# A change to a kernel

A Trainium2 kernel in raw Bass. Each change is traced through the code before it is run; then its result is given, and at the end why.

## The inputs

The reference program's inputs, by name, type and shape:

~~~text
L0_attn_hidden_states: float32 [4, 1024, 256]
L0_attn_Wq: float32 [256, 256]
L0_attn_bq: float32 [256]
L0_attn_Wk: float32 [256, 256]
L0_attn_bk: float32 [256]
L0_attn_Wv: float32 [256, 256]
L0_attn_bv: float32 [256]
L0_attn_Wo: float32 [256, 256]
L0_attn_bo: float32 [256]
L0_attn_emb_rel_k: float32 [1, 9, 16]
L0_attn_emb_rel_v: float32 [1, 9, 16]
L0_ffn_gate_w: float32 [256, 8]
L0_ffn_gate_b: float32 [8]
L0_ffn_w1: float32 [8, 256, 1024]
L0_ffn_w3: float32 [8, 256, 1024]
L0_ffn_w2: float32 [8, 1024, 256]
~~~

## The kernel

This version passes the check below. Parts that the changes do not touch are left out, as marked.

~~~python
import concourse.bass as bass
from concourse import mybir
from contextlib import ExitStack
F32 = mybir.dt.float32
BF16 = mybir.dt.bfloat16
ALU = mybir.AluOpType
ACT = mybir.ActivationFunctionType
AX = mybir.AxisListType
P = 128
NB, L, E = 4, 1024, 256
H, D = 16, 16
T = NB * L
NT = T // P
TB = L // P
KC = E // P
CH = 512
NC = T // CH
CT = CH // P
W = 4
NM = 2 * W + 1
HG = 4
NG = NB * H // HG
# ... lines 23 to 25 left out
BW = P + 2 * W
X = 8
F = 1024
FC = F // P
TS = 2 * P
NS = 2 * T // TS + X - 1
# ... lines 32 to 36 left out
def after(eng, sem, value):
    if not (isinstance(value, int) and value <= 0):
        eng.wait_ge(sem, value)
def scratch(nc):
    def dram(name, shape, dt):
        return nc.dram_tensor(name, shape, dt, kind="Internal").ap()
# ... lines 43 to 55 left out
        def sb(name, shape, dt=F32):
            return ctx.enter_context(nc.sbuf_tensor("a_" + name, shape, dt))
        def ps(name, shape, dt=F32):
            return ctx.enter_context(nc.psum_tensor("a_" + name, shape, dt))
        def sem(name):
            return ctx.enter_context(nc.semaphore("a_" + name))
# ... lines 62 to 70 left out
        xt = sb("xt", [P, CT, E])
# ... lines 72 to 79 left out
        part = [sb(f"part{i}", [P, 2 * KC, CH], BF16) for i in range(3)]
# ... lines 81 to 87 left out
        w_in, const_ok, x_in = sem("w_in"), sem("const_ok"), sem("x_in")
# ... lines 89 to 95 left out
        x_v = x.rearrange("(n i p) e -> n p i e", p=P, i=CT)
# ... lines 97 to 174 left out
                    def link(ins, k):
                        ins.then_inc(dchain, 1)
                        dve.wait_ge(dchain, n * STEPS + k)
# ... lines 178 to 270 left out
                            last = nc.tensor.transpose(pT[:, k, i * P:(i + 1) * P], xn[:, i, k * P:(k + 1) * P], c["ident"][:])
# ... lines 272 to 305 left out
def band_scores(nc, c, dr, band, bmax):
    with ExitStack() as ctx:
        def sb(name, shape, dt=F32):
            return ctx.enter_context(nc.sbuf_tensor("b_" + name, shape, dt))
        def sem(name):
            return ctx.enter_context(nc.semaphore("b_" + name))
        BUF = 2
        q = sb("q", [P, BUF, E])
        ks = sb("ks", [P, BUF, NM * E])
        prod = sb("prod", [P, BUF, NM, H, D])
        dot = sb("dot", [P, BUF, NM * H])
        q_in = [sem(f"q_in{i}") for i in range(BUF)]
        mul_ok, sum_ok, chain = sem("mul_ok"), sem("sum_ok"), sem("chain")
        q_v = dr["q"].rearrange("(n p) e -> n p e", p=P)
        def windows(n):
            v = dr["k"][0:T, :].rearrange("(n p) e -> n p e", p=P)[n]
            return bass.AP(v.tensor, v.offset, [[E, P], [1, NM * E]])
        with nc.Block() as block:
            @block.sync
            def _(sp):
                def load(t, u):
                    sp.dma_start(q[:, u, :], q_v[t]).then_inc(q_in[u], 16)
                    sp.dma_start(ks[:, u, :], windows(t)).then_inc(q_in[u], 16)
                for u in range(BUF):
                    load(u, u)
                with sp.Fori(0, NT // BUF - 1) as r:
                    for u in range(BUF):
                        sp.wait_ge(mul_ok, BUF * r + u + 1)
                        load(BUF * r + BUF + u, u)
            @block.gpsimd
            def _(pool):
                with pool.Fori(0, NT // BUF) as r:
                    for u in range(BUF):
                        pool.wait_ge(q_in[u], 32 * r + 32)
                        pool.wait_ge(sum_ok, BUF * r)
                        nc.gpsimd.tensor_tensor(
                            prod[:, u].rearrange("p m h d -> p m (h d)"), ks[:, u, :].rearrange("p (m e) -> p m e", m=NM),
                            q[:, u:u + 1, :].broadcast_to([P, NM, E]), ALU.mult).then_inc(mul_ok, 1)
# ... lines 344 to 356 left out
def attention(nc, c, dr, bmax, neg, oa, dst, zero_out):
# ... lines 358 to 360 left out
    with ExitStack() as ctx:
        def sb(name, shape, dt=F32):
            return ctx.enter_context(nc.sbuf_tensor("t_" + name, shape, dt))
        def ps(name, shape, dt=F32):
            return ctx.enter_context(nc.psum_tensor("t_" + name, shape, dt))
        def sem(name):
            return ctx.enter_context(nc.semaphore("t_" + name))
        def sems(name):
            return [sem(f"{name}{i}") for i in range(2)]
# ... lines 370 to 389 left out
        s1_ok, mx_ok, chain, mparts_ok, mt_ps_ok, mt_ok, m_in = (
            sem("s1_ok"), sem("mx_ok"), sem("chain"), sem("mparts_ok"), sem("mt_ps_ok"), sem("mt_ok"), sem("m_in"))
        s2_ok, exp_ok, pv_ok, ot_ok, otT_ok, oa_ok = (
            sem("s2_ok"), sem("exp_ok"), sem("pv_ok"), sem("ot_ok"), sem("otT_ok"), sem("oa_ok"))
# ... lines 394 to 403 left out
        with nc.Block() as block:
            @block.sync
            def _(sp):
                def load1(g, u):
                    for dst, src in ((q1, sq), (k1, sk)):
                        sp.dma_start(dst[0:ROWS, u], src[g]).then_inc(in1[u], 16)
                def load2(g, b, gg, u):
                    for dst, src in ((q2, sq), (k2, sk)):
                        sp.dma_start(dst[0:ROWS, u], src[g]).then_inc(in2[u], 16)
# ... lines 413 to 421 left out
                sp.dma_start(xn[:], dr["xn"].rearrange("(n p) e -> p n e", p=P)).then_inc(xn_in, 16)
                maximum(0, 0)
                load2(1, 0, 1, 1)
                def step(g, b2, g2, u, more1=True, more2=True):
                    if more1:
                        sp.wait_ge(s1_ok, XS * (g + 2))
                        load1(g + 3, 1 - u)
                    maximum(g + 1, 1 - u)
                    if more2:
                        sp.wait_ge(pv_ok, 2 * TB * (g + 1))
                        load2(g + 2, b2, g2, u)
# ... lines 433 to 445 left out
            def _(pool):
                for u in range(2):
                    nc.gpsimd.memset(k2[ROWS:ROWS + MROWS, u], 1.0).then_inc(ones_ok, 1)
                pool.wait_ge(zero_out, 16 * N_ZERO)
                pool.wait_ge(xn_in, 16)
                for t in range(NT):
                    for k in range(2):
                        nc.gpsimd.indirect_dma_start(
                            out=dr["xs"], out_offset=bass.IndirectOffsetOnAxis(ap=dst[:, t, k:k + 1], axis=0),
                            in_=xn[:, t, :], in_offset=None).then_inc(sent, 16)
                pool.wait_ge(sent, 32 * NT)
# ... lines 457 to 494 left out
                        last = nc.tensor.transpose(misc[:, i * P:(i + 1) * P], ot[:, i * P:(i + 1) * P], c["ident"][:])
# ... lines 496 to 537 left out
            def _(dve):
# ... lines 539 to 541 left out
                def maxima(b, v):
                    def link(ins, k):
                        ins.then_inc(chain, 1)
                        dve.wait_ge(chain, g * CHAIN + k)
                    g, u = NG // NB * b + v, v % 2
                    for n in range(XS):
                        dve.wait_ge(s1_ok, g * XS + n + 1)
                        nc.vector.reduce_max(mx[:, n // (2 * TB), n // 2 % TB, n % 2:n % 2 + 1],
                                             s1[:, turn(u, n, XS), :], AX.X).then_inc(mx_ok, 1)
# ... lines 551 to 556 left out
                    nc.vector.tensor_tensor(neg_v[:, b, v], mparts[:, 0], mparts[:, 1], ALU.add).then_inc(mparts_ok, 1)
# ... lines 558 to 568 left out
            def _(act):
                def copy_sums(g, half):
                    act.wait_ge(pv_ok, 2 * TB * g + TB * (half + 1))
                    after(act, otT_ok, 2 * g + half)
                    nc.scalar.copy(ot[:], po[:]).then_inc(ot_ok, 1)
                oa_v = oa[:].rearrange("p (b s i) (g h) v -> p b s g i h v", i=CT, s=2, h=HG)
                def keep_rows(b, v, half):
                    act.wait_ge(otT_ok, 2 * (NG // NB * b + v) + half + 1)
                    nc.scalar.copy(oa_v[:, b, half, v],
                                   misc[:].rearrange("p (i h v) -> p i h v", h=HG, v=VW)[:, :, :, 0:D + 1]).then_inc(oa_ok, 1)
                def exps(b, v, before=None):
                    g, u = NG // NB * b + v, v % 2
                    for n in range(XS):
                        k = n // HG
                        act.wait_ge(s2_ok, g * XS + n + 1)
                        if n % HG == 0:
                            after(act, pv_ok, freed(g, u, k, 2 * TB))
                        nc.scalar.activation(pr[:, turn(u, k, 2 * TB), n % HG], s2[:, turn(u, n, XS)], ACT.Exp).then_inc(exp_ok, 1)
                        if n == 3 and before:
                            copy_sums(g - 1, 1)
                        if n == 16 and before:
                            keep_rows(*before, 1)
                        if n == 36:
                            copy_sums(g, 0)
                        if n == 48:
                            keep_rows(b, v, 0)
                final = NG // NB - 1
                exps(0, 0)
                for v in range(1, final + 1):
                    exps(0, v, (0, v - 1))
                with act.Fori(1, NB) as b:
                    exps(b, 0, (b - 1, final))
                    for v in range(1, final + 1):
# ... lines 602 to 817 stand in the diff
        def sb(name, shape, dt=F32):
            return ctx.enter_context(nc.sbuf_tensor("r_" + name, shape, dt))
        def sem(name):
            return ctx.enter_context(nc.semaphore("r_" + name))
        KMAX = T // TS
        iota_e = sb("iota_e", [P, X])
        iota_k = sb("iota_k", [P, KMAX])
        iota_s = sb("iota_s", [1, NS])
        iota_i = sb("iota_i", [P, NS], I32)
        tri = sb("tri", [P, P], BF16)
# ... lines 828 to 831 left out
        first = sb("first", [P, 2, NT])
# ... lines 833 to 841 left out
        slots = sb("slots", [P, X])
# ... lines 843 to 845 left out
        pick = sb("pick", [P, 2, NT, X])
# ... lines 847 to 851 left out
        made, chain, gap_ok, eg_ok, chosen_ok, count_ok, dst_ok = (
            sem("made"), sem("chain"), sem("gap_ok"), sem("eg_ok"), sem("chosen_ok"), sem("count_ok"), sem("dst_ok"))
# ... lines 854 to 858 left out
        with nc.Block() as block:
            @block.sync
            def _(sp):
                sp.wait_ge(made, CONST)
                v = dr["xs"].rearrange("(z p r) e -> z p (r e)", p=P, r=6)
                for i in range(N_ZERO):
                    sp.dma_start(v[i], zero[:]).then_inc(zero_out, 16)
            @block.gpsimd
            def _(pool):
                count = [0]
                def then(ins):
                    count[0] += 1
                    ins.then_inc(made, 1)
# ... lines 872 to 882 left out
            def _(dve):
                count = [0]
                def then(ins):
                    count[0] += 1
                    ins.then_inc(chain, 1)
                    dve.wait_ge(chain, count[0])
# ... lines 889 to 901 left out
                nc.vector.tensor_tensor(chosen[:], hot[:, 0], hot[:, 1], ALU.add).then_inc(chosen_ok, 1)
# ... lines 903 to 910 left out
                a, step = 0, 1
                while step < NT:
                    then(nc.vector.tensor_copy(scan[:, 1 - a, 0:step, :], scan[:, a, 0:step, :]))
                    then(nc.vector.tensor_tensor(scan[:, 1 - a, step:, :], scan[:, a, step:, :], scan[:, a, 0:NT - step, :], ALU.add))
                    a, step = 1 - a, 2 * step
# ... lines 916 to 919 left out
                b, step = 0, 1
                while step < X:
                    then(nc.vector.tensor_copy(ends[:, 1 - b, 0:step], ends[:, b, 0:step]))
                    then(nc.vector.tensor_tensor(ends[:, 1 - b, step:], ends[:, b, step:], ends[:, b, 0:X - step], ALU.add))
                    b, step = 1 - b, 2 * step
# ... lines 925 to 928 left out
                then(nc.vector.tensor_tensor(place[:], place[:], over_n(start[:]), ALU.add))
                for k in range(2):
                    then(nc.vector.tensor_tensor(pick[:, k], hot[:, k], place[:], ALU.mult))
                    then(nc.vector.tensor_reduce(where[:, k, :], pick[:, k], AX.X, ALU.add))
                then(nc.vector.tensor_tensor(past[:], iota_s[:].rearrange("p (s o) -> p s o", o=1).broadcast_to([1, NS, X]),
                                             ends[0:1, b, :].rearrange("p (o e) -> p o e", o=1).broadcast_to([1, NS, X]), ALU.is_ge))
                then(nc.vector.tensor_reduce(tab[:], past[:], AX.X, ALU.add))
                then(nc.vector.tensor_scalar_min(tab[:], tab[:], float(X - 1)))
                then(nc.vector.tensor_copy(table[:], tab[:]))
                nc.vector.tensor_copy(dst[:], where[:].rearrange("p k n -> p n k")).then_inc(dst_ok, 1)
            @block.scalar
            def _(act):
                act.wait_ge(gap_ok, 1)
                nc.scalar.activation(eg[:], gap[:], ACT.Exp).then_inc(eg_ok, 1)
            @block.tensor
            def _(pe):
                pe.wait_ge(made, CONST)
# ... lines 946 to 952 stand in the diff
        def ps(name, shape, dt=F32):
            return ctx.enter_context(nc.psum_tensor("e_" + name, shape, dt))
        def sem(name):
            return ctx.enter_context(nc.semaphore("e_" + name))
        def sems(name):
# ... lines 958 to 964 stand in the diff
        xr = sb("xr", [P, 2, ST, E])
        xT = sb("xT", [P, 2, KC, TS])
# ... lines 967 to 973 stand in the diff
        xt_ps, xt_ok, a_ok, g_ok, h_ok, y_ps, y_ok = (
# ... lines 975 to 1025 stand in the diff
                                                    start=(k == 0), stop=(k == KC - 1))
                    last.then_inc(a_ok, 1)
                def outputs(s, u, f):
                    pe.wait_ge(h_ok, s * FC + f + 1)
                    if f == 0:
                        after(pe, y_ok, s)
                    for i in range(ST):
                        last = nc.tensor.matmul(py[:, i, 0:E], hT[:, u, f, i * P:(i + 1) * P], w2s[:, u, f, :],
# ... lines 1034 to 1042 stand in the diff
                        hidden(s, u, f)
                        if f >= LAG:
                            outputs(s, u, f - LAG)
                        elif not first:
# ... lines 1047 to 1086 stand in the diff
    with ExitStack() as ctx:
        def sb(name, shape, dt=F32):
            return ctx.enter_context(nc.sbuf_tensor("c_" + name, shape, dt))
        def sem(name):
            return ctx.enter_context(nc.semaphore("c_" + name))
        BUF = 4
        y = sb("y", [P, BUF, 2, E])
        half = sb("half", [P, BUF, E])
        o = sb("o", [P, BUF, E])
        y_in, part_ok, o_ok, o_out = (
            [sem(f"y_in{i}") for i in range(BUF)], sem("part_ok"), sem("o_ok"), [sem(f"o_out{i}") for i in range(BUF)])
        out_v = out.rearrange("(n p) e -> n p e", p=P)
        with nc.Block() as block:
            @block.gpsimd
            def _(pool):
                for t in range(NT):
                    u = t % BUF
                    after(pool, o_ok, t - BUF + 1)
                    for k in range(2):
                        nc.gpsimd.indirect_dma_start(
                            out=y[:, u, k, :], out_offset=None, in_=dr["ys"],
                            in_offset=bass.IndirectOffsetOnAxis(ap=dst[:, t, k:k + 1], axis=0)).then_inc(y_in[u], 16)
            @block.vector
            def _(dve):
                with dve.Fori(0, NT // BUF) as r:
                    for u in range(BUF):
# ... lines 1113 to 1115 left out
                        nc.vector.scalar_tensor_tensor(out=half[:, u, :], in0=y[:, u, 0, :], scalar=gates[:, t, 0:1],
                                                       in1=res[:, t, :], op0=ALU.mult, op1=ALU.add).then_inc(part_ok, 1)
                        dve.wait_ge(part_ok, t + 1)
                        nc.vector.scalar_tensor_tensor(out=o[:, u, :], in0=y[:, u, 1, :], scalar=gates[:, t, 1:2],
                                                       in1=half[:, u, :], op0=ALU.mult, op1=ALU.add).then_inc(o_ok, 1)
            @block.sync
            def _(sp):
                with sp.Fori(0, NT // BUF) as r:
                    for u in range(BUF):
                        t = BUF * r + u
                        sp.wait_ge(o_ok, t + 1)
                        sp.dma_start(out_v[t], o[:, u, :]).then_inc(o_out[u], 16)
                for u in range(BUF):
                    sp.wait_ge(o_out[u], 16 * NT // BUF)
def constants(nc, c):
    with ExitStack() as ctx:
        made = ctx.enter_context(nc.semaphore("const_made"))
        with nc.Block() as block:
            @block.gpsimd
            def _(pool):
                count = [0]
                def then(ins):
                    count[0] += 1
                    ins.then_inc(made, 1)
# ... lines 1140 to 1145 left out
                then(nc.gpsimd.affine_select(out=c["far"][:], in_=c["far"][:], compare_op=ALU.is_ge, fill=0.0, base=0,
                                             pattern=[[1, BW]], channel_multiplier=-1))
                then(nc.gpsimd.affine_select(out=c["far"][:], in_=c["far"][:], compare_op=ALU.is_ge, fill=0.0, base=2 * W,
                                             pattern=[[-1, BW]], channel_multiplier=1))
                then(nc.gpsimd.memset(c["edge"][:], 0.0))
                first = c["edge"][:].rearrange("p (b i) m -> p b i m", i=TB)[:, :, 0, :]
                final = c["edge"][:].rearrange("p (b i) m -> p b i m", i=TB)[:, :, TB - 1, :]
                then(nc.gpsimd.affine_select(out=first, in_=first, compare_op=ALU.is_ge, fill=FAR, base=-W,
                                             pattern=[[0, NB], [1, NM]], channel_multiplier=1))
                then(nc.gpsimd.affine_select(out=final, in_=final, compare_op=ALU.is_ge, fill=FAR, base=P - 1 + W,
                                             pattern=[[0, NB], [-1, NM]], channel_multiplier=-1))
def build(nc, x, Wq, bq, Wk, bk, Wv, bv, Wo, bo, rel_k, rel_v, gate_w, gate_b, w1, w3, w2, out, stages=9):
    with ExitStack() as ctx:
        def sb(name, shape, dt=F32):
            return ctx.enter_context(nc.sbuf_tensor(name, shape, dt))
        c = dict(ident=sb("ident", [P, P]), ident16=sb("ident16", [P, P], BF16), far=sb("far", [P, BW], BF16),
                 edge=sb("edge", [P, NT, NM]))
# ... lines 1163 to 1165 left out
        dr = scratch(nc)
        band = sb("band", [P, NT, NM, H])
        neg = sb("neg", [P, NT, H])
        oa = sb("oa", [P, NT, H, D + 1])
        dst = sb("dst", [P, NT, 2], mybir.dt.int32)
        gates = sb("gates", [P, NT, 2])
        table = sb("table", [1, NS], mybir.dt.int32)
        constants(nc, c)
        with ExitStack() as early:
            def sb_early(name, shape, dt=F32):
                return early.enter_context(nc.sbuf_tensor(name, shape, dt))
            bmax = sb_early("bmax", [P, NT, H])
            logits = sb_early("logits", [P, NT, X])
            norm_and_project(nc, c, dr, x, Wq, bq, Wk, bk, Wv, bv, rel_k, gate_w, gate_b, band, logits)
            if stages < 2: return
            zero = sb_early("zero", [P, 6 * E])
            zero_out = early.enter_context(nc.semaphore("zero_out"))
            route(nc, c, dr, logits, dst, gates, table, zero, zero_out)
            if stages == 2: return
# ... lines 1185 to 1197 stand in the diff
def kernel(**inputs):
    import numpy as _np
    import concourse.bacc as _bacc
    from concourse.bass_utils import run_bass_kernel_spmd as _run
    nc = _bacc.Bacc("TRN2", target_bir_lowering=False, num_devices=1)
    arrays, args = {}, []
    for name in _INS:
        a = _np.ascontiguousarray(inputs[name])
        arrays[f"in_{name}_dram"] = a
        args.append(nc.dram_tensor(f"in_{name}_dram", a.shape, mybir.dt.from_np(a.dtype), kind="ExternalInput").ap())
    args.append(nc.dram_tensor("out_0_dram", (NB, L, E), F32, kind="ExternalOutput").ap())
# ... lines 1209 to 1211 left out
~~~

## The check

Each version is built for the chip and then run in the instruction-level simulator with its race detector on. The run must end, and the outputs must be finite and agree with the reference within bounds. A version can fail by a data race, a semaphore race, a deadlock, NaN or inf, wrong values, a read of memory that it has not written, or a refusal by the build. The simulator fills memory that was never written with NaN and refuses most reads of bytes that still belong to an earlier tile.

## Change 1, to the kernel above

~~~diff
--- before.py
+++ after.py
@@ -602,216 +602,6 @@
                         exps(b, v, (b, v - 1))
                 copy_sums(NG - 1, 1)
                 keep_rows(NB - 1, final, 1)
-def finish(nc, c, dr, x, Wo, bo, rel_v, band, neg, oa, res):
-    with ExitStack() as ctx:
-        def sb(name, shape, dt=F32):
-            return ctx.enter_context(nc.sbuf_tensor("f_" + name, shape, dt))
-        def ps(name, shape, dt=F32):
-            return ctx.enter_context(nc.psum_tensor("f_" + name, shape, dt))
-        def sem(name):
-            return ctx.enter_context(nc.semaphore("f_" + name))
-        M0 = P // H
-        R1 = (NM - M0) * H
-        wo = sb("wo", [P, KC, E])
-        bob = sb("bob", [P, E])
-        rv = sb("rv", [P, 2, D])
-        pick = sb("pick", [P, H, M0])
-        hsel = sb("hsel", [P, H])
-        rvm = sb("rvm", [P, 2, H, D])
-        vs = sb("vs", [P, 2, NM, E])
-        xt = sb("xt", [P, 2, E])
-        bs = sb("bs", [P, 2, NM * H])
-        e = sb("e", [P, 2, NM * H])
-        prod = sb("prod", [P, 2, NM, E])
-        eT0 = sb("eT0", [P, 2, P])
-        eT1 = sb("eT1", [R1, 2, P])
-        es = sb("es", [P, H])
-        z = sb("z", [P, H])
-        rz = sb("rz", [P, H])
-        o1 = sb("o1", [P, E])
-        o2 = sb("o2", [P, E])
-        o3 = sb("o3", [P, E])
-        on = sb("on", [P, 2, E])
-        onT = sb("onT", [P, 2, KC, P])
-        y = sb("y", [P, E])
-        pe_t = ps("pe_t", [P, CH])
-        prv = ps("prv", [P, CH])
-        pon = ps("pon", [P, CH])
-        py = ps("py", [P, CH])
-        w_in, set_ok, v_in = sem("w_in"), sem("set_ok"), [sem(f"v_in{i}") for i in range(2)]
-        bs_ok, e_ok, prod_ok, et_ps_ok, et_ok, rv_ok = (
-            sem("bs_ok"), sem("e_ok"), sem("prod_ok"), sem("et_ps_ok"), sem("et_ok"), sem("rv_ok"))
-        chain, on_ok, on_ps_ok, ont_ok, y_ok, res_ok = (
-            sem("chain"), sem("on_ok"), sem("on_ps_ok"), sem("ont_ok"), sem("y_ok"), sem("res_ok"))
-        x_v = x.rearrange("(n p) e -> n p e", p=P)
-        def windows(n):
-            v = dr["v"][0:T, :].rearrange("(n p) e -> n p e", p=P)[n]
-            return bass.AP(v.tensor, v.offset, [[E, P], [1, NM * E]])
-        with nc.Block() as block:
-            @block.sync
-            def _(sp):
-                sp.dma_start(wo[:], Wo.rearrange("(k p) e -> p k e", p=P)).then_inc(w_in, 16)
-                sp.dma_start(bob[:], bo.rearrange("(o e) -> o e", o=1).broadcast_to([P, E])).then_inc(w_in, 16)
-                for m in range(NM):
-                    r = m % M0 * H
-                    sp.dma_start(rv[r:r + H, m // M0, :], rel_v[0, m:m + 1, :].broadcast_to([H, D])).then_inc(w_in, 16)
-                def load(t, u):
-                    sp.dma_start(vs[:, u].rearrange("p m e -> p (m e)"), windows(t)).then_inc(v_in[u], 16)
-                    sp.dma_start(xt[:, u, :], x_v[t]).then_inc(v_in[u], 16)
-                load(0, 0)
-                load(1, 1)
-                with sp.Fori(0, NT // 2 - 1) as r:
-                    for u in range(2):
-                        sp.wait_ge(res_ok, 2 * r + u + 1)
-                        load(2 * r + 2 + u, u)
-            @block.gpsimd
-            def _(pool):
-                nc.gpsimd.memset(pick[:], 0.0).then_inc(set_ok, 1)
-                pool.wait_ge(set_ok, 1)
-                nc.gpsimd.affine_select(out=pick[:], in_=pick[:], compare_op=ALU.not_equal, fill=1.0, base=0,
-                                        pattern=[[-1, H], [-H, M0]], channel_multiplier=1).then_inc(set_ok, 1)
-                with pool.Fori(0, NT // 2) as r:
-                    for u in range(2):
-                        t = 2 * r + u
-                        pool.wait_ge(e_ok, t + 1)
-                        pool.wait_ge(v_in[u], 32 * r + 32)
-                        pool.wait_ge(on_ok, 2 * r)
-                        nc.gpsimd.tensor_tensor(
-                            prod[:, u].rearrange("p m (h d) -> p (m h) d", d=D),
-                            vs[:, u].rearrange("p m (h d) -> p (m h) d", d=D),
-                            e[:, u, :].rearrange("p (q o) -> p q o", o=1).broadcast_to([P, NM * H, D]),
-                            ALU.mult).then_inc(prod_ok, 1)
-            @block.vector
-            def _(dve):
-                dve.wait_ge(set_ok, 2)
-                nc.vector.tensor_reduce(hsel[:], pick[:], AX.X, ALU.add).then_inc(chain, 1)
-                dve.wait_ge(chain, 1)
-                dve.wait_ge(w_in, 16 * (2 + NM))
-                for k, rows in ((0, P), (1, R1)):
-                    last = nc.vector.tensor_tensor(
-                        rvm[0:rows, k], rv[0:rows, k, :].rearrange("p (o d) -> p o d", o=1).broadcast_to([rows, H, D]),
-                        hsel[0:rows, :].rearrange("p (h o) -> p h o", o=1).broadcast_to([rows, H, D]), ALU.mult)
-                last.then_inc(chain, 1)
-                BASE, STEPS = 2, 6
-                def shifted(t, u):
-                    nc.vector.tensor_tensor(bs[:, u, :].rearrange("p (m h) -> p m h", h=H), band[:, t],
-                                            neg[:, t].rearrange("p (o h) -> p o h", o=1).broadcast_to([P, NM, H]), ALU.add).then_inc(bs_ok, 1)
-                def rows(t, u, r):
-                    def link(ins, k):
-                        ins.then_inc(chain, 1)
-                        dve.wait_ge(chain, t * STEPS + BASE + k)
-                    dve.wait_ge(prod_ok, t + 1)
-                    nc.vector.tensor_reduce(es[:], e[:, u, :].rearrange("p (m h) -> p h m", h=H), AX.X, ALU.add).then_inc(chain, 1)
-                    nc.vector.tensor_reduce(o1[:], prod[:, u].rearrange("p m e -> p e m"), AX.X, ALU.add).then_inc(chain, 1)
-                    dve.wait_ge(chain, t * STEPS + BASE + 2)
-                    nc.vector.tensor_tensor(z[:], es[:], oa[:, t, :, D], ALU.add).then_inc(chain, 1)
-                    nc.vector.tensor_tensor(o2[:].rearrange("p (h d) -> p h d", d=D), o1[:].rearrange("p (h d) -> p h d", d=D),
-                                            oa[:, t, :, 0:D], ALU.add).then_inc(chain, 1)
-                    dve.wait_ge(chain, t * STEPS + BASE + 4)
-                    nc.vector.reciprocal(rz[:], z[:]).then_inc(chain, 1)
-                    dve.wait_ge(rv_ok, t + 1)
-                    nc.vector.tensor_tensor(o3[:], o2[:], prv[:, 0:E], ALU.add).then_inc(chain, 1)
-                    dve.wait_ge(chain, t * STEPS + BASE + 6)
-                    nc.vector.tensor_tensor(on[:, u, :].rearrange("p (h d) -> p h d", d=D),
-                                            o3[:].rearrange("p (h d) -> p h d", d=D),
-                                            rz[:].rearrange("p (h o) -> p h o", o=1).broadcast_to([P, H, D]),
-                                            ALU.mult).then_inc(on_ok, 1)
-                def result(t, u):
-                    dve.wait_ge(y_ok, t + 1)
-                    nc.vector.tensor_tensor(y[:], py[:, 0:E], xt[:, u, :], ALU.add).then_inc(yc, 1)
-                    dve.wait_ge(yc, t + 1)
-                    nc.vector.tensor_tensor(res[:, t, :], y[:], bob[:], ALU.add).then_inc(res_ok, 1)
-                yc = sem("yc")
-                shifted(0, 0)
-                shifted(1, 1)
-                rows(0, 0, 0)
-                with dve.Fori(0, NT // 2 - 1) as r:
-                    shifted(2 * r + 2, 0)
-                    rows(2 * r + 1, 1, r)
-                    result(2 * r, 0)
-                    shifted(2 * r + 3, 1)
-                    rows(2 * r + 2, 0, r)
-                    result(2 * r + 1, 1)
-                rows(NT - 1, 1, 0)
-                result(NT - 2, 0)
-                result(NT - 1, 1)
-            @block.scalar
-            def _(act):
-                def exps(t, u):
-                    act.wait_ge(bs_ok, t + 1)
-                    nc.scalar.activation(e[:, u, :], bs[:, u, :], ACT.Exp).then_inc(e_ok, 1)
-                def columns(t, u):
-                    act.wait_ge(et_ps_ok, t + 1)
-                    nc.scalar.copy(eT0[:, u, :], pe_t[:, 0:P])
-                    nc.scalar.copy(eT1[:, u, :], pe_t[0:R1, P:2 * P]).then_inc(et_ok, 1)
-                def normed(t, u):
-                    act.wait_ge(on_ps_ok, t + 1)
-                    nc.scalar.copy(onT[:, u], pon[:, 0:E].rearrange("p (k t) -> p k t", k=KC)).then_inc(ont_ok, 1)
-                exps(0, 0)
-                columns(0, 0)
-                exps(1, 1)
-                with act.Fori(0, NT // 2 - 1) as r:
-                    columns(2 * r + 1, 1)
-                    normed(2 * r, 0)
-                    exps(2 * r + 2, 0)
-                    columns(2 * r + 2, 0)
-                    normed(2 * r + 1, 1)
-                    exps(2 * r + 3, 1)
-                columns(NT - 1, 1)
-                normed(NT - 2, 0)
-                normed(NT - 1, 1)
-            @block.tensor
-            def _(pe):
-                def columns(t, u):
-                    pe.wait_ge(e_ok, t + 1)
-                    after(pe, et_ok, t)
-                    nc.tensor.transpose(pe_t[:, 0:P], e[:, u, 0:P], c["ident"][:])
-                    nc.tensor.transpose(pe_t[0:R1, P:2 * P], e[:, u, P:P + R1], c["ident"][:]).then_inc(et_ps_ok, 1)
-                def relative(t, u):
-                    pe.wait_ge(et_ok, t + 1)
-                    after(pe, on_ok, t)
-                    nc.tensor.matmul(prv[:, 0:E], eT0[:, u, :], rvm[:, 0].rearrange("p h d -> p (h d)"), start=True, stop=False)
-                    nc.tensor.matmul(prv[:, 0:E], eT1[:, u, :], rvm[0:R1, 1].rearrange("p h d -> p (h d)"),
-                                     start=False, stop=True).then_inc(rv_ok, 1)
-                def project(t, u):
-                    pe.wait_ge(on_ok, t + 1)
-                    after(pe, ont_ok, t)
-                    for k in range(KC):
-                        last = nc.tensor.transpose(pon[:, k * P:(k + 1) * P], on[:, u, k * P:(k + 1) * P], c["ident"][:])
-                    last.then_inc(on_ps_ok, 1)
-                def output(t, u):
-                    pe.wait_ge(ont_ok, t + 1)
-                    after(pe, res_ok, t)
-                    for k in range(KC):
-                        last = nc.tensor.matmul(py[:, 0:E], onT[:, u, k, :], wo[:, k, :], start=(k == 0), stop=(k == KC - 1))
-                    last.then_inc(y_ok, 1)
-                pe.wait_ge(w_in, 16 * (2 + NM))
-                pe.wait_ge(chain, 2)
-                columns(0, 0)
-                relative(0, 0)
-                with pe.Fori(0, NT // 2 - 1) as r:
-                    columns(2 * r + 1, 1)
-                    project(2 * r, 0)
-                    relative(2 * r + 1, 1)
-                    output(2 * r, 0)
-                    columns(2 * r + 2, 0)
-                    project(2 * r + 1, 1)
-                    relative(2 * r + 2, 0)
-                    output(2 * r + 1, 1)
-                columns(NT - 1, 1)
-                project(NT - 2, 0)
-                relative(NT - 1, 1)
-                output(NT - 2, 0)
-                project(NT - 1, 1)
-                output(NT - 1, 1)
-def store(nc, res, out):
-    with ExitStack() as ctx:
-        stored = ctx.enter_context(nc.semaphore("stored"))
-        with nc.Block() as block:
-            @block.sync
-            def _(sp):
-                sp.dma_start(out.rearrange("(n p) e -> p n e", p=P), res[:]).then_inc(stored, 16)
-                sp.wait_ge(stored, 16)
 def route(nc, c, dr, logits, dst, gates, table, zero, zero_out):
     I32 = mybir.dt.int32
     with ExitStack() as ctx:
@@ -946,7 +736,7 @@
                 pe.wait_ge(chosen_ok, 1)
                 nc.tensor.matmul(pc[:], tri[:], chosen[:].rearrange("p n e -> p (n e)"), start=True, stop=True)
                 nc.tensor.matmul(pt[:], ones[:], chosen[:].rearrange("p n e -> p (n e)"), start=True, stop=True).then_inc(count_ok, 1)
-def experts(nc, c, dr, w1, w3, w2, table):
+def finish_and_experts(nc, c, dr, x, Wo, bo, rel_v, band, neg, oa, w1, w3, w2, table):
     with ExitStack() as ctx:
         def sb(name, shape, dt=F32):
             return ctx.enter_context(nc.sbuf_tensor("e_" + name, shape, dt))
@@ -958,7 +748,7 @@
             return [sem(f"{name}{i}") for i in range(2)]
         ST = TS // P
         LAG = 2
-        PA = 4
+        PA = 3
         w1s = sb("w1s", [P, 2, KC, F])
         w3s = sb("w3s", [P, 2, KC, F])
         w2s = sb("w2s", [P, 2, FC, E])
@@ -967,7 +757,7 @@
         sg = sb("sg", [P, 2, TS])
         hT = sb("hT", [P, 2, FC, TS])
         y = sb("y", [P, 2, ST, E])
-        px = ps("px", [P, 2, KC, TS])
+        px = ps("px", [P, KC, TS])
         pa = ps("pa", [P, PA, 2, TS])
         py = ps("py", [P, ST, CH])
         w_in, x_in, y_out = sems("w_in"), sems("x_in"), sems("y_out")
@@ -975,51 +765,142 @@
             sem("xt_ps"), sem("xt_ok"), sem("a_ok"), sem("g_ok"), sem("h_ok"), sem("y_ps"), sem("y_ok"))
         xs = dr["xs"].rearrange("(s i p) e -> s p i e", p=P, i=ST)
         ys = dr["ys"].rearrange("(s i p) e -> s p i e", p=P, i=ST)
+        M0 = P // H
+        R1 = (NM - M0) * H
+        TSLOTS = NT // 2
+        HF = FC // 2
+        wo = sb("wo", [P, KC, E])
+        bob = sb("bob", [P, E])
+        rv = sb("rv", [P, 2, D])
+        pick = sb("pick", [P, H, M0])
+        hsel = sb("hsel", [P, H])
+        rvm = sb("rvm", [P, 2, H, D])
+        vs = sb("vs", [P, 2, NM, E])
+        xt = sb("xt", [P, 2, E])
+        xb = sb("xb", [P, 2, E])
+        bs = sb("bs", [P, 2, NM * H])
+        e = sb("e", [P, 2, 2, NM * H])
+        prod = sb("prod", [P, 2, NM, E])
+        eT0 = sb("eT0", [P, 2, P])
+        eT1 = sb("eT1", [R1, 2, P])
+        es = sb("es", [P, H])
+        z = sb("z", [P, H])
+        rz = sb("rz", [P, H])
+        o1 = sb("o1", [P, E])
+        o2 = sb("o2", [P, E])
+        o3 = sb("o3", [P, E])
+        on = sb("on", [P, 2, E])
+        onT = sb("onT", [P, 2, KC, P])
+        pcol = ps("pcol", [P, 2, E])
+        prow = ps("prow", [P, 2, E])
+        c_in, set_ok, v_in = sem("c_in"), sem("set_ok"), sems("v_in")
+        bs_ok, e_ok, prod_ok, et_ps_ok, et_ok, rv_ok = (
+            sem("bs_ok"), sem("e_ok"), sem("prod_ok"), sem("et_ps_ok"), sem("et_ok"), sem("rv_ok"))
+        chain, on_ok, on_ps_ok, ont_ok, att_ok, res_ok = (
+            sem("chain"), sem("on_ok"), sem("on_ps_ok"), sem("ont_ok"), sem("att_ok"), sem("res_ok"))
+        x_v = x.rearrange("(n p) e -> n p e", p=P)
+        res = oa[:].rearrange("p n h v -> p n (h v)")[:, :, 0:E]
+        def windows(n):
+            v = dr["v"][0:T, :].rearrange("(n p) e -> n p e", p=P)[n]
+            return bass.AP(v.tensor, v.offset, [[E, P], [1, NM * E]])
         def slots(eng, body):
-            body(0, 0, 0, first=True)
-            with eng.Fori(0, (NS - 3) // 2) as r:
+            for s in (0, 1, 2):
+                body(s, s % 2, s // 2)
+            with eng.Fori(1, TSLOTS // 2 - 1) as r:
                 body(2 * r + 1, 1, r)
                 body(2 * r + 2, 0, r + 1)
-            body(NS - 2, 1, (NS - 2) // 2)
-            body(NS - 1, 0, (NS - 1) // 2, final=True)
+            for s in (TSLOTS - 1, TSLOTS):
+                body(s, s % 2, s // 2)
+            with eng.Fori(TSLOTS // 2, (NS - 3) // 2) as r:
+                body(2 * r + 1, 1, r, tiles=False)
+                body(2 * r + 2, 0, r + 1, tiles=False)
+            for s in (NS - 2, NS - 1):
+                body(s, s % 2, s // 2, tiles=False)
+        def stages(f, s, tiles, table):
+            if tiles:
+                j = f // HF
+                for stage, behind in table.get(f % HF, ()):
+                    t = 2 * s + j - behind
+                    if not isinstance(t, int) or 0 <= t < NT:
+                        stage(t, (j - behind) % 2)
         with nc.Block() as block:
             @block.sync
             def _(sp):
                 def load(s, u):
-                    e = sp.value_load(table[0:1, bass.ds(s, 1)], min_val=0, max_val=X - 1)
+                    ex = sp.value_load(table[0:1, bass.ds(s, 1)], min_val=0, max_val=X - 1)
                     sp.dma_start(xr[:, u], xs[s]).then_inc(x_in[u], 16)
-                    sp.dma_start(w1s[:, u], w1[e].rearrange("(k p) f -> p k f", p=P)).then_inc(w_in[u], 16)
-                    sp.dma_start(w3s[:, u], w3[e].rearrange("(k p) f -> p k f", p=P)).then_inc(w_in[u], 16)
-                    sp.dma_start(w2s[:, u], w2[e].rearrange("(k p) f -> p k f", p=P)).then_inc(w_in[u], 16)
-                def step(s, u):
-                    sp.wait_ge(y_ps, s + 1)
-                    load(s + 2, u)
+                    sp.dma_start(w1s[:, u], w1[ex].rearrange("(k p) f -> p k f", p=P)).then_inc(w_in[u], 16)
+                    sp.dma_start(w3s[:, u], w3[ex].rearrange("(k p) f -> p k f", p=P)).then_inc(w_in[u], 16)
+                    sp.dma_start(w2s[:, u], w2[ex].rearrange("(k p) f -> p k f", p=P)).then_inc(w_in[u], 16)
+                def load_tile(t, u):
+                    sp.dma_start(vs[:, u].rearrange("p m e -> p (m e)"), windows(t)).then_inc(v_in[u], 16)
+                    sp.dma_start(xt[:, u, :], x_v[t]).then_inc(v_in[u], 16)
+                def slot(s, u, k, tiles=True):
+                    if not isinstance(s, int) or 0 < s < NS - 1:
+                        sp.wait_ge(y_ps, s)
+                        load(s + 1, 1 - u)
+                    if tiles and not (isinstance(s, int) and s >= TSLOTS - 1):
+                        for i in range(2):
+                            sp.wait_ge(prod_ok, 2 * s + i + 1)
+                            load_tile(2 * s + 2 + i, i)
                 load(0, 0)
+                load_tile(0, 0)
+                load_tile(1, 1)
+                sp.dma_start(wo[:], Wo.rearrange("(k p) e -> p k e", p=P)).then_inc(c_in, 16)
+                sp.dma_start(bob[:], bo.rearrange("(o e) -> o e", o=1).broadcast_to([P, E])).then_inc(c_in, 16)
+                for m in range(NM):
+                    r = m % M0 * H
+                    sp.dma_start(rv[r:r + H, m // M0, :], rel_v[0, m:m + 1, :].broadcast_to([H, D])).then_inc(c_in, 16)
                 load(1, 1)
-                with sp.Fori(0, (NS - 2) // 2) as r:
-                    step(2 * r, 0)
-                    step(2 * r + 1, 1)
-                for s in range((NS - 2) // 2 * 2, NS - 2):
-                    step(s, s % 2)
+                slots(sp, slot)
             @block.gpsimd
             def _(pool):
-                def put(s, u, k, first=False, final=False):
+                def put(s, u, k):
                     pool.wait_ge(y_ok, s + 1)
                     pool.dma_start(ys[s], y[:, u]).then_inc(y_out[u], 16)
-                slots(pool, put)
+                def products(t, u, su, k):
+                    pool.wait_ge(v_in[u], 32 * (k + 1))
+                    if u == 0:
+                        after(pool, res_ok, t - 1)
+                    else:
+                        after(pool, res_ok, t - 2 + 1)
+                    nc.gpsimd.tensor_tensor(xb[:, u, :], xt[:, u, :], bob[:], ALU.add)
+                    after(pool, on_ok, t - 1)
+                    nc.gpsimd.tensor_tensor(
+                        prod[:, u].rearrange("p m (h d) -> p (m h) d", d=D),
+                        vs[:, u].rearrange("p m (h d) -> p (m h) d", d=D),
+                        e[:, su, u, :].rearrange("p (q o) -> p q o", o=1).broadcast_to([P, NM * H, D]),
+                        ALU.mult).then_inc(prod_ok, 1)
+                def slot(s, u, k, tiles=True):
+                    tiles = tiles and not (isinstance(s, int) and s >= TSLOTS)
+                    if tiles:
+                        pool.wait_ge(e_ok, s + 1)
+                        products(2 * s, 0, u, s)
+                    if not isinstance(s, int) or s > 0:
+                        put(s - 1, 1 - u, k)
+                    if tiles:
+                        products(2 * s + 1, 1, u, s)
+                nc.gpsimd.memset(pick[:], 0.0).then_inc(set_ok, 1)
+                pool.wait_ge(set_ok, 1)
+                nc.gpsimd.affine_select(out=pick[:], in_=pick[:], compare_op=ALU.not_equal, fill=1.0, base=0,
+                                        pattern=[[-1, H], [-H, M0]], channel_multiplier=1).then_inc(set_ok, 1)
+                pool.wait_ge(c_in, 16 * (2 + NM))
+                slots(pool, slot)
+                put(NS - 1, (NS - 1) % 2, 0)
                 pool.wait_ge(y_out[0], 16 * ((NS + 1) // 2))
                 pool.wait_ge(y_out[1], 16 * (NS // 2))
             @block.tensor
             def _(pe):
                 def columns(s, u, k):
                     pe.wait_ge(x_in[u], 16 * (k + 1))
-                    after(pe, xt_ok, s - 1)
+                    after(pe, xt_ok, s)
                     for j in range(KC):
                         for i in range(ST):
-                            last = nc.tensor.transpose(px[:, u, j, i * P:(i + 1) * P], xr[:, u, i, j * P:(j + 1) * P], c["ident"][:])
+                            last = nc.tensor.transpose(px[:, j, i * P:(i + 1) * P], xr[:, u, i, j * P:(j + 1) * P], c["ident"][:])
                     last.then_inc(xt_ps, 1)
                 def hidden(s, u, f):
-                    after(pe, h_ok, s * FC + f - PA + 1)
+                    before = f - PA if f >= PA else max(g for g in range(FC) if g % PA == f % PA) - FC
+                    after(pe, h_ok, s * FC + before + 1)
                     for j, w in enumerate((w1s, w3s)):
                         for k in range(KC):
                             last = nc.tensor.matmul(pa[:, f % PA, j, :], w[:, u, k, f * P:(f + 1) * P], xT[:, u, k, :],
@@ -1034,9 +915,33 @@
                                                 start=(f == 0), stop=(f == FC - 1))
                     if f == FC - 1:
                         last.then_inc(y_ps, 1)
-                def slot(s, u, k, first=False, final=False):
+                def exp_columns(t, j, s, u):
+                    pe.wait_ge(e_ok, s + 1)
+                    after(pe, ont_ok, t - 1)
+                    nc.tensor.transpose(pcol[:, 0, 0:P], e[:, u, j, 0:P], c["ident"][:])
+                    nc.tensor.transpose(pcol[0:R1, 0, P:2 * P], e[:, u, j, P:P + R1], c["ident"][:]).then_inc(et_ps_ok, 1)
+                def relative(t, j):
+                    pe.wait_ge(et_ok, t + 1)
+                    after(pe, on_ok, t)
+                    after(pe, res_ok, t - 1)
+                    nc.tensor.matmul(prow[:, 0, :], eT0[:, j, :], rvm[:, 0].rearrange("p h d -> p (h d)"), start=True, stop=False)
+                    nc.tensor.matmul(prow[:, 0, :], eT1[:, j, :], rvm[0:R1, 1].rearrange("p h d -> p (h d)"),
+                                     start=False, stop=True).then_inc(rv_ok, 1)
+                def row_columns(t, j):
+                    pe.wait_ge(on_ok, t + 1)
+                    after(pe, et_ok, min(t + 2, NT) if isinstance(t, int) else t + 2)
+                    for k in range(KC):
+                        last = nc.tensor.transpose(pcol[:, 1, k * P:(k + 1) * P], on[:, j, k * P:(k + 1) * P], c["ident"][:])
+                    last.then_inc(on_ps_ok, 1)
+                def project(t, j):
+                    pe.wait_ge(ont_ok, t + 1)
+                    for k in range(KC):
+                        last = nc.tensor.matmul(prow[:, 1, :], onT[:, j, k, :], wo[:, k, :], start=(k == 0), stop=(k == KC - 1))
+                    last.then_inc(att_ok, 1)
+                def slot(s, u, k, tiles=True):
+                    first, final = isinstance(s, int) and s == 0, isinstance(s, int) and s == NS - 1
                     if first:
-                        columns(s, u, k)
+                        columns(0, 0, 0)
                     pe.wait_ge(xt_ok, s + 1)
                     pe.wait_ge(w_in[u], 48 * (k + 1))
                     for f in range(FC):
@@ -1047,40 +952,114 @@
                             outputs(s - 1, 1 - u, FC - LAG + f)
                         if f == FC - 3 and not final:
                             columns(s + 1, 1 - u, k + u)
+                        stages(f, s, tiles, {0: [(row_columns, 2)], 1: [(relative, 1)],
+                                             2: [(project, 2), (lambda t, j: exp_columns(t, j, s, u), 0)]})
                     if final:
                         for f in range(FC - LAG, FC):
                             outputs(s, u, f)
+                pe.wait_ge(c_in, 16 * (2 + NM))
+                pe.wait_ge(chain, 2)
                 slots(pe, slot)
             @block.scalar
             def _(act):
                 def keep_columns(s, u):
                     act.wait_ge(xt_ps, s + 1)
-                    nc.scalar.copy(xT[:, u], px[:, u]).then_inc(xt_ok, 1)
+                    nc.scalar.copy(xT[:, u], px[:]).then_inc(xt_ok, 1)
                 def keep_outputs(s, u, k):
                     act.wait_ge(y_ps, s + 1)
-                    act.wait_ge(y_out[u], 16 * k)
+                    after(act, y_out[u], 16 * k)
                     nc.scalar.copy(y[:, u], py[:, :, 0:E]).then_inc(y_ok, 1)
-                def slot(s, u, k, first=False, final=False):
+                def exps(s, u):
+                    act.wait_ge(bs_ok, s + 1)
+                    nc.scalar.activation(e[:, u], bs[:], ACT.Exp).then_inc(e_ok, 1)
+                def keep_exp_columns(t, j):
+                    act.wait_ge(et_ps_ok, t + 1)
+                    nc.scalar.copy(eT0[:, j, :], pcol[:, 0, 0:P])
+                    nc.scalar.copy(eT1[:, j, :], pcol[0:R1, 0, P:2 * P]).then_inc(et_ok, 1)
+                def keep_row_columns(t, j):
+                    act.wait_ge(on_ps_ok, t + 1)
+                    nc.scalar.copy(onT[:, j], pcol[:, 1, :].rearrange("p (k t) -> p k t", k=KC)).then_inc(ont_ok, 1)
+                def slot(s, u, k, tiles=True):
+                    first, final = isinstance(s, int) and s == 0, isinstance(s, int) and s == NS - 1
                     if first:
-                        keep_columns(s, u)
+                        keep_columns(0, 0)
                     for f in range(FC):
                         act.wait_ge(a_ok, s * FC + f + 1)
                         after(act, h_ok, s * FC + f - 1)
                         nc.scalar.activation(sg[:, f % 2, :], pa[:, f % PA, 0, :], ACT.Silu).then_inc(g_ok, 1)
+                        if f == 0 and tiles and not (isinstance(s, int) and s >= TSLOTS):
+                            exps(s, u)
                         if f == LAG - 1 and not first:
                             keep_outputs(s - 1, 1 - u, k if u else k - 1)
                         if f == FC - 2 and not final:
                             keep_columns(s + 1, 1 - u)
+                        stages(f, s, tiles, {1: [(keep_row_columns, 2)], 3: [(keep_exp_columns, 0)]})
                     if final:
                         keep_outputs(s, u, k)
                 slots(act, slot)
             @block.vector
             def _(dve):
-                def slot(s, u, k, first=False, final=False):
+                BASE, STEPS = 2, 7
+                def shifted(s):
+                    after(dve, e_ok, s)
+                    for i in range(2):
+                        last = nc.vector.tensor_tensor(
+                            bs[:, i, :].rearrange("p (m h) -> p m h", h=H), band[:, 2 * s + i],
+                            neg[:, 2 * s + i].rearrange("p (o h) -> p o h", o=1).broadcast_to([P, NM, H]), ALU.add)
+                    last.then_inc(bs_ok, 1)
+                def link(ins):
+                    ins.then_inc(chain, 1)
+                def linked(t, k):
+                    dve.wait_ge(chain, t * STEPS + BASE + k)
+                def totals(t, j, u):
+                    dve.wait_ge(prod_ok, t + 1)
+                    link(nc.vector.tensor_reduce(es[:], e[:, u, j, :].rearrange("p (m h) -> p h m", h=H), AX.X, ALU.add))
+                    linked(t, 1)
+                    link(nc.vector.tensor_tensor(z[:], es[:], oa[:, t, :, D], ALU.add))
+                    linked(t, 2)
+                    link(nc.vector.reciprocal(rz[:], z[:]))
+                def window_sum(t, j, part):
+                    cols = slice(part * P, (part + 1) * P)
+                    link(nc.vector.tensor_reduce(o1[:, cols], prod[:, j, :, cols].rearrange("p m e -> p e m"), AX.X, ALU.add))
+                def rows(t, j):
+                    linked(t, 5)
+                    link(nc.vector.tensor_tensor(o2[:].rearrange("p (h d) -> p h d", d=D), o1[:].rearrange("p (h d) -> p h d", d=D),
+                                                 oa[:, t, :, 0:D], ALU.add))
+                    dve.wait_ge(rv_ok, t + 1)
+                    after(dve, att_ok, t)
+                    linked(t, 6)
+                    link(nc.vector.tensor_tensor(o3[:], o2[:], prow[:, 0, :], ALU.add))
+                    linked(t, 7)
+                    after(dve, on_ps_ok, t - 1)
+                    nc.vector.tensor_tensor(on[:, j, :].rearrange("p (h d) -> p h d", d=D),
+                                            o3[:].rearrange("p (h d) -> p h d", d=D),
+                                            rz[:].rearrange("p (h o) -> p h o", o=1).broadcast_to([P, H, D]),
+                                            ALU.mult).then_inc(on_ok, 1)
+                def result(t, j):
+                    dve.wait_ge(att_ok, t + 1)
+                    nc.vector.tensor_tensor(res[:, t, :], prow[:, 1, :], xb[:, j, :], ALU.add).then_inc(res_ok, 1)
+                def slot(s, u, k, tiles=True):
                     after(dve, y_ps, s - 1)
                     for f in range(FC):
                         dve.wait_ge(g_ok, s * FC + f + 1)
                         nc.vector.tensor_tensor(hT[:, u, f, :], sg[:, f % 2, :], pa[:, f % PA, 1, :], ALU.mult).then_inc(h_ok, 1)
+                        stages(f, s, tiles, {
+                            0: [(lambda t, j: totals(t, j, u if j == 0 else 1 - u), 1)],
+                            1: [(lambda t, j: window_sum(t, j, 0), 1)],
+                            2: [(lambda t, j: window_sum(t, j, 1), 1)],
+                            3: [(result, 2), (rows, 1)]})
+                        if f == FC - 1 and tiles and not (isinstance(s, int) and s >= TSLOTS - 1):
+                            shifted(s + 1)
+                dve.wait_ge(set_ok, 2)
+                nc.vector.tensor_reduce(hsel[:], pick[:], AX.X, ALU.add).then_inc(chain, 1)
+                dve.wait_ge(chain, 1)
+                dve.wait_ge(c_in, 16 * (2 + NM))
+                for k, rows_in in ((0, P), (1, R1)):
+                    last = nc.vector.tensor_tensor(
+                        rvm[0:rows_in, k], rv[0:rows_in, k, :].rearrange("p (o d) -> p o d", o=1).broadcast_to([rows_in, H, D]),
+                        hsel[0:rows_in, :].rearrange("p (h o) -> p h o", o=1).broadcast_to([rows_in, H, D]), ALU.mult)
+                last.then_inc(chain, 1)
+                shifted(0)
                 slots(dve, slot)
 def combine(nc, c, dr, dst, gates, res, out):
     I32 = mybir.dt.int32
@@ -1185,13 +1164,8 @@
             band_scores(nc, c, dr, band, bmax)
             attention(nc, c, dr, bmax, neg, oa, dst, zero_out)
             if stages < 4: return
-        res = sb("res", [P, NT, E])
-        finish(nc, c, dr, x, Wo, bo, rel_v, band, neg, oa, res)
-        if stages < 5:
-            store(nc, res, out)
-            return
-        experts(nc, c, dr, w1, w3, w2, table)
-        combine(nc, c, dr, dst, gates, res, out)
+        finish_and_experts(nc, c, dr, x, Wo, bo, rel_v, band, neg, oa, w1, w3, w2, table)
+        combine(nc, c, dr, dst, gates, oa[:].rearrange("p n h v -> p n (h v)")[:, :, 0:E], out)
 _INS = ['L0_attn_hidden_states', 'L0_attn_Wq', 'L0_attn_bq', 'L0_attn_Wk', 'L0_attn_bk', 'L0_attn_Wv', 'L0_attn_bv',
         'L0_attn_Wo', 'L0_attn_bo', 'L0_attn_emb_rel_k', 'L0_attn_emb_rel_v', 'L0_ffn_gate_w', 'L0_ffn_gate_b',
         'L0_ffn_w1', 'L0_ffn_w3', 'L0_ffn_w2']
~~~

### Trace

1. Hunks in order.
- `finish` and `store` are removed, with all `f_` buffers, `pe_t`, `prv`, `pon`, `py` and their waits.
- `experts` becomes `finish_and_experts`.
- `PA` goes from 4 to 3.
- `px` loses its double buffer and becomes [P, KC, TS].
- New SBUF tiles, new PSUM `pcol` and `prow` [P, 2, E], new semaphores, `res` as a view of `oa`, and new `slots` and `stages`. The SP and Pool bodies are rewritten, and `products` now writes `xb`.
- PE: new waits in `columns` and `hidden`; new `exp_columns`, `relative`, `row_columns`, `project`.
- ACT and DVE gain the tile stages.
- `build` passes the `oa` view to `combine`.

2. Constants and PSUM. T=4096, NT=32, TS=256, NS=32+7=39, FC=8, HF=4, TSLOTS=16. Per partition, `px` takes 2 KiB, `pa` 3×2 KiB, `py` 2×2 KiB, `pcol` 2 KiB and `prow` 2 KiB. The total is 16 KiB, exactly 8 banks, and every tile is a whole number of banks.

3. SBUF bytes per partition.
- Persistent: `ident` 512, `ident16` 256, `far` 272, `edge` 1152, `band` 18432, `neg` 2048, `oa` 34816, `dst` 256, `gates` 256, `table` 156, together 58156.
- Experts: weights 49152, `xr` 4096, `xT` 4096, `sg` 2048, `hT` 16384, `y` 4096, together 79872.
- New: `wo` 2048, `bob` 1024, `rv` 128, `pick` 512, `hsel` 64, `rvm` 2048, `vs` 18432, `xt` 2048, `xb` 2048, `bs` 1152, `e` 2304, `prod` 18432, `eT0` and `eT1` 2048, `es`/`z`/`rz` 192, `o1` to `o3` 3072, `on` 2048, `onT` 2048, together 59648.

The sum is 197676 bytes, about 193 KiB, against about 208 KiB. Lines 1163 to 1165 are left out. The printed tiles leave about 15 KiB.

4. `slots` covers s=0,1,2; then r=1..6 gives 3..14; then 15,16; then r=8..17 gives 17..36; then 37,38. All 39 slots run once. At s=16 `stages` keeps only t<32, so `row_columns(30)`, `row_columns(31)` and `relative(31)` still run.

5. `hidden` with PA=3. Banks by f are 0,1,2,0,1,2,0,1. For f=0, `before` = 6−8 = −2, so the wait is h_ok ≥ 8s−1, which covers f=6 of the previous slot on bank 0. For f=1 the wait is 8s, covering f=7 on bank 1. For f=2 it is 8s−2, covering f=5 on bank 2. Each matches the last reader of that bank.

6. Single `px`. `columns(s)` waits xt_ok ≥ s, the copy of slot s−1 out of the same bank. ACT copies only after xt_ps ≥ s+1, so the two engines alternate on it.

7. Bank `pcol`, shared by PE and ACT. PE order is `row_columns(t-2)`, `exp_columns(t)`, `row_columns(t-1)`. `exp_columns(t)` waits ont_ok ≥ t−1, the copy of row columns t−2. `row_columns(t-1)` waits et_ok ≥ t+1, the copy of exp columns t. Both ACT reads finish before the next write. For t=31 the clamp `min(t + 2, NT)` gives 32, the final value of et_ok.

8. Bank `prow`, shared by PE and DVE. PE order is `relative(t)`, `project(t-1)`; DVE order is `result(t-1)`, `rows(t)`.
- `relative(t)` waits on_ok ≥ t and res_ok ≥ t−1, which cover `rows(t-1)` and `result(t-2)`, the last DVE reads.
- `rows(t)` waits att_ok ≥ t, so `project(t-1)` is done before its read.
- `project(t-1)` with `start=True` follows the finished `relative(t)` group. It clears bits only, so the data in `prow[:, 0]` stays.

No collision on this bank.

9. `chain` on DVE. Setup gives 2. Each tile adds `totals` 3, `window_sum` 2, `rows` 2, which is 7 = STEPS. For tile 0 the waits are 3, 4, 7, 8, 9, matching the increments. `rz` is covered by `linked(t, 5)`. `res[:, t]` overwrites columns 0..255 of row t of `oa`, after `rows(t)` and `totals(t)` read them; att_ok ≥ t+1 descends from on_ok ≥ t+1, so that overwrite is ordered.

10. SP and Pool counts. `v_in[u]` gains 32 per slot and `products` waits 32(s+1). `load_tile(2s+2+i)` waits prod_ok ≥ 2s+i+1. Both branches on `u` give res_ok ≥ t−1, which covers `result(t-2)`, the previous reader of `xb[:, u]`. In slot s, res_ok ≥ 2s comes from `result(2s-1)` at f=7 of slot s, and `products(2s+1)` is first needed by `totals` at f=0 of slot s+1. `put(s-1)` precedes it and needs y_ok ≥ s, given at f=1. No cycle appears here.

11. Pool setup. `affine_select` is followed by `pool.wait_ge(c_in, 176)`, which orders `bob` before its first read. Operands of both Pool products are in SBUF and legal.

12. The new Pool add. `nc.gpsimd.tensor_tensor(xb[:, u, :], xt[:, u, :], bob[:], ALU.add)` carries no `then_inc`. Two later accesses by other engines depend on it. DVE `result(t)` reads `xb[:, j, :]` after att_ok ≥ t+1, which descends from prod_ok ≥ t+1. SP overwrites `xt[:, i, :]` after prod_ok ≥ 2s+i+1. Does prod_ok, attached to the next Pool instruction, cover the add? The Trainium skill, GPSIMD Engine Reference, states that Pool is strict FIFO only per Q7 core, and that consecutive Pool instructions are no barrier between cores. It also states that an instruction completes when all eight cores have finished it. Core k handles partitions 16k..16k+15 of both instructions in order, so completion of the product implies each core has passed its share of the add. The same pattern on ACT, `eT0` copied without an increment before `eT1`, rests on the strict FIFO queue. This closes by per-core order.

13. Write-after-read on `e`. `exps(s, u)` overwrites `e[:, u]` from slot s−2. It waits bs_ok ≥ s+1, from `shifted(s)` at the end of slot s−1. On DVE, `totals(2s-3)` ran at f=0 of slot s−1, after prod_ok ≥ 2s−2, with `linked` waits after its read. PE's `exp_columns(2s-3)` is covered by ACT's own wait on et_ps_ok. All readers are ordered.

14. Same-engine reuse on DVE. `window_sum(t)` writes `o1` that `rows(t-1)` read; `linked(t-1, 6)` lies between. `prod[:, u]` is rewritten after on_ok ≥ t−1. `o3` and `rz` are read by the `on` product of t−1 and rewritten in tile t. `rz` is rewritten in `totals(t)` with waits only on prod_ok ≥ t+1 (on_ok ≥ t−1) and `chain`; it is a later write on DVE with two instructions and two waits between, and `linked(t, 1)` waits for a reduce issued after the `on` product of t−1. This is the thinnest order found.

15. Cross-engine cycle test, slot 1. PE at f=0 runs `row_columns(0)`, needing on_ok ≥ 1 from DVE f=7 of slot 0. That needs rv_ok ≥ 1 from PE f=5 of slot 0, after et_ok ≥ 1 from ACT f=3. `project(0)` at f=2 needs ont_ok ≥ 1 from ACT f=1. `totals(1)` needs `products(1)`, which waits on values ≤ 0. Every dependency traced here points to an earlier f.

16. Weighing. Space fits, counts agree, both shared banks alternate, and no wait cycle was found. The riskiest new access is the unsignalled `xb` write, closed by `.then_inc(prod_ok, 1)` on the following Pool instruction. A race report there or on `rz` is the possible failure. The forecast is a pass.

Verdict before the run: it passes the check (chance of passing: 57 in 100).

### Result

The version passed the check.

## Why change 1 passed

A near version failed with a data race:

~~~text
PsumBankConflict: PSUM bank conflict (core 0): Activation READ(e_pcol) and the earlier PE WRITE(e_pcol) both use PSUM bank 6, partitions 0-31, and nothing orders them: the earlier instruction is PE instruction #5022 and engine Activation is only synchronized with PE instructions through #5020.
Prior Instruction I-14374 :  PE Matmult out=[dt.float32@e_pcol_set+128:[[512, 16], [1, 128]]] in=[dt.float32@ident_set:[[128, 128], [1, 128]], dt.float32@e_e_set+416:[[576, 128], [1, 16]]] start_tensor_calc=True stop_tensor_calc=True is_transpose=True tile_size=(128, 32) tile_position=(0, 0)  update:S[e_et_ps_ok]++1
[cut]
~~~

From that version to this one (the hunks that bear on the fault; 4 others are left out):

~~~diff
--- before.py
+++ after.py
@@ -918,5 +918,5 @@
                 def exp_columns(t, j, s, u):
                     pe.wait_ge(e_ok, s + 1)
-                    after(pe, et_ok, t)
+                    after(pe, ont_ok, t - 1)
                     nc.tensor.transpose(pcol[:, 0, 0:P], e[:, u, j, 0:P], c["ident"][:])
                     nc.tensor.transpose(pcol[0:R1, 0, P:2 * P], e[:, u, j, P:P + R1], c["ident"][:]).then_inc(et_ps_ok, 1)
@@ -929,5 +930,5 @@
                 def row_columns(t, j):
                     pe.wait_ge(on_ok, t + 1)
-                    after(pe, ont_ok, t)
+                    after(pe, et_ok, min(t + 2, NT) if isinstance(t, int) else t + 2)
                     for k in range(KC):
                         last = nc.tensor.transpose(pcol[:, 1, k * P:(k + 1) * P], on[:, j, k * P:(k + 1) * P], c["ident"][:])
@@ -953,7 +953,6 @@
                         if f == FC - 3 and not final:
                             columns(s + 1, 1 - u, k + u)
-                        stages(f, s, tiles, {0: [(relative, 1), (row_columns, 2)],
-                                             1: [(lambda t, j: exp_columns(t, j, s, u), 0)],
-                                             2: [(project, 2)]})
+                        stages(f, s, tiles, {0: [(row_columns, 2)], 1: [(relative, 1)],
+                                             2: [(project, 2), (lambda t, j: exp_columns(t, j, s, u), 0)]})
                     if final:
                         for f in range(FC - LAG, FC):
@@ -995,5 +994,5 @@
                         if f == FC - 2 and not final:
                             keep_columns(s + 1, 1 - u)
-                        stages(f, s, tiles, {1: [(keep_row_columns, 2)], 2: [(keep_exp_columns, 0)]})
+                        stages(f, s, tiles, {1: [(keep_row_columns, 2)], 3: [(keep_exp_columns, 0)]})
                     if final:
                         keep_outputs(s, u, k)
~~~

The tightest place is `pcol`. [P, 2, E] in fp32 is 2 KiB per partition, one bank, so both halves share it. The Trainium skill, PSUM — Partial Sum Buffer, states that two engines on one bank and quadrant collide even at disjoint columns. The message applies the same rule.

The near version guarded each half separately. Besides `e_ok` for its input, `exp_columns(t)` waited only `after(pe, et_ok, t)`, the last read of `pcol[:, 0]`. It ran at f%HF=1, where ACT's `keep_row_columns(t-2)` reads `pcol[:, 1]`.

The message's writer is the second transpose of `exp_columns`: output `e_pcol_set+128`, 16 partitions (R1), update `e_et_ps_ok`. Its input offset 416 = 288+128 gives u=1, j=0, likely tile 2 in slot 1. The reader is not printed. ACT reads `pcol` in two stages only, and `keep_exp_columns` is ordered against this write by `et_ps_ok` and `et_ok`. That leaves `keep_row_columns(t-2)`, whose own wait is `on_ps_ok` alone.

This version makes each PE write wait for the last ACT read of the other half. `after(pe, ont_ok, t - 1)` holds `exp_columns(t)` behind the copy of row columns t−2. The wait `et_ok` ≥ t+2, clamped to NT=32, holds `row_columns(t)` behind the copy of exp columns t+1. The stage tables set the cycle per half slot: PE writes at f%HF=0, ACT reads at 1, PE writes at 2, ACT reads at 3. A chip run: not run.

The trace in hindsight. Step 7 decided it: both `pcol` waits are counted correctly. Step 16 ranked `xb` riskiest; the near version broke at `pcol`.

Step 14, "two instructions and two waits between", is false. At least three instructions lie between (the `hT` multiply, the reduce, the add) and four waits (`g_ok`, `prod_ok`, two `linked`).

Step 15, "waits on values ≤ 0", is false: `products(1)` also waits `v_in[1]` ≥ 32.

Step 12 cites the wrong page for one point: the strict FIFO order per Q7 core is stated in the Trainium skill, TensorE: Matmul & The Clock Gate, not in the GPSIMD page.

The pass settles that the detector reports neither `xb` nor `rz`; on the chip, not run. Step 3's margin excluded left-out lines; the build settles the fit.

To carry over. When a change packs two PSUM uses into one bank, check each TensorE write against the other engine's last read of either half, not only of its own columns. Follow the interleaved stage order by hand to find which read that is.
